# A change to a kernel

A Trainium2 kernel in raw Bass. Each change is traced through the code before it is run; then its result is given, and at the end why.

## The inputs

From the reference program:

~~~python
kernel_name = 'mk_metaformer_d2_conv_nhwc768_r4_f30307'
~~~

The reference program's inputs, by name, type and shape:

~~~text
x: float32 [4, 32, 32, 192]
L0_conv_qkv_w: float32 [576, 192]
L0_conv_qkv_b: float32 [576]
L0_conv_proj_w: float32 [192, 192]
L0_conv_proj_b: float32 [192]
L0_conv_rel_pos_h: float32 [63, 16]
L0_conv_rel_pos_w: float32 [63, 16]
L0_ffn_gate_w: float32 [8, 192]
L0_ffn_gate_bank: float32 [8, 192, 384]
L0_ffn_up_bank: float32 [8, 192, 384]
L0_ffn_down_bank: float32 [8, 384, 192]
L1_conv_qkv_w: float32 [576, 192]
L1_conv_qkv_b: float32 [576]
L1_conv_proj_w: float32 [192, 192]
L1_conv_proj_b: float32 [192]
L1_conv_rel_pos_h: float32 [63, 16]
L1_conv_rel_pos_w: float32 [63, 16]
L1_ffn_ln1_g: float32 [192]
L1_ffn_ln1_b: float32 [192]
L1_ffn_in_w: float32 [576, 192]
L1_ffn_in_b: float32 [576]
L1_ffn_out_w: float32 [192, 192]
L1_ffn_out_b: float32 [192]
L1_ffn_mlp_w1: float32 [192, 768]
L1_ffn_mlp_b1: float32 [768]
L1_ffn_mlp_w2: float32 [768, 192]
L1_ffn_mlp_b2: float32 [192]
L1_ffn_ln2_g: float32 [192]
L1_ffn_ln2_b: float32 [192]
L1_ffn_gate_w: float32 [4, 192]
L1_ffn_gate_b: float32 [4]
L1_ffn_exp_w1: float32 [4, 192, 768]
L1_ffn_exp_b1: float32 [4, 768]
L1_ffn_exp_w2: float32 [4, 768, 192]
L1_ffn_exp_b2: float32 [4, 192]
~~~

## The kernel

This version passes the check below. Parts that the changes do not touch are left out, as marked.

~~~python
from contextlib import ExitStack
import numpy as np
import concourse.bass as bass
from concourse import mybir
F32 = mybir.dt.float32
F16 = mybir.dt.float16
U32 = mybir.dt.uint32
ALU = mybir.AluOpType
ACT = mybir.ActivationFunctionType
AX = mybir.AxisListType
B, SIDE, C, NH, HD = 4, 32, 192, 12, 16
L = SIDE * SIDE
T = B * L
P = 128
TILES = T // P
CHUNK = 512
C0, C1 = P, C - P
GROUPS = 3
GH = NH // GROUPS
GW = GH * HD
KT = L // P
QSIDE = SIDE // 2
Q = QSIDE * QSIDE
PAIRS = B * NH // 2
RING = 3
R_REL = 0
R_QK = 64
R_MAX = 96
R_LOW = 97
R_END = R_LOW + HD
QUARTERS = 4
def ts(i, n):
    return bass.ts(i, n)
class Pool:
# ... lines 35 to 47 left out
    def sb(self, name, width, dt=F32, parts=P):
        return self.stack.enter_context(self.nc.sbuf_tensor(f"{self.name}_{name}", [parts, width], dt))
    def ps(self, name, width=CHUNK):
        return self.stack.enter_context(self.nc.psum_tensor(f"{self.name}_{name}", [P, width], F32))
    def sem(self, name):
        s = self.stack.enter_context(self.nc.semaphore(f"{self.name}_{name}"))
        self.sems.append(s)
        return s
def linker(engine, sem):
    count = [0]
    def link(ins):
        count[0] += 1
        ins.then_inc(sem, 1)
        engine.wait_ge(sem, count[0])
    return link
def layer_norm(nc, name, src, eps, store=None, turned_to=None, gain=None, shift=None, ident=None, parts=None):
    with Pool(nc, name) as m:
        st = m.sb("stats", TILES * 6)
        mean, mdiff, vsum, var, std, rstd = (m.sb(n, TILES) for n in ("mean", "mdiff", "vsum", "var", "std", "rstd"))
        s_stats, s_chain, s_std = m.sem("stats"), m.sem("chain"), m.sem("std")
        s_ready = m.sem("ready")
        s_norm, s_turned, s_evac = m.sem("norm"), m.sem("turned"), m.sem("evac")
        s_stored = m.sem("stored")
        s_hi, s_lo, s_f32 = m.sem("hi"), m.sem("lo"), m.sem("f32")
# ... lines 72 to 75 left out
        with nc.Block() as block:
            @block.vector
            def _(dve):
                with dve.Fori(0, TILES // 8) as it:
                    for j in range(8):
                        t = it * 8 + j
                        dve.bn_stats(st[:, ts(t, 6)], src[:, ts(t, C)]).then_inc(s_stats, 1)
# ... lines 83 to 99 left out
                if store is not None:
                    with dve.Fori(0, TILES // 8) as it:
                        for j in range(8):
                            t = it * 8 + j
                            dve.tensor_scalar(store[:, ts(t, C)], src[:, ts(t, C)], mean[:, ts(t, 1)],
                                              rstd[:, ts(t, 1)], ALU.subtract, ALU.mult).then_inc(s_stored, 1)
                    dve.wait_ge(s_stored, TILES)
                else:
                    dve.sem_inc(s_turned, 2)
                    with dve.Fori(0, TILES // 8) as it:
                        for u in range(2):
                            dve.wait_ge(s_turned, it * 2 + (u + 1))
                            for j in range(4):
                                t = it * 8 + (4 * u + j)
                                dve.tensor_scalar(nrm[u][:, j * C:(j + 1) * C], src[:, ts(t, C)],
                                                  mean[:, ts(t, 1)], rstd[:, ts(t, 1)],
                                                  ALU.subtract, ALU.mult).then_inc(s_norm, 1)
                    if parts is not None:
                        xa_hi, xa_lo, xb = parts
                        with dve.Fori(0, TILES // 8) as it:
                            for u in range(2):
                                dve.wait_ge(s_evac, it * 4 + (2 * u + 6))
                                cols = ts(it * 2 + u, CHUNK)
# ... lines 123 to 128 left out
            def _(act):
# ... lines 130 to 133 left out
                with act.Fori(0, TILES // 8) as it:
                    for u in range(2):
                        act.wait_ge(s_turned, it * 2 + (u + 3))
                        cols = ts(it * 2 + u, CHUNK)
# ... lines 138 to 150 left out
            def _(pe):
# ... lines 152 to 154 left out
                with pe.Fori(0, TILES // 8) as it:
                    for u in range(2):
                        pe.wait_ge(s_norm, it * 8 + (4 * u + 4))
                        pe.wait_ge(s_evac, it * 4 + (2 * u + 2))
                        for j in range(4):
                            pe.transpose(t0[u][:, j * P:(j + 1) * P], nrm[u][:, j * C:j * C + C0], ident)
                            ins = pe.transpose(t1[u][0:C1, j * P:(j + 1) * P],
                                               nrm[u][:, j * C + C0:(j + 1) * C], ident)
                        ins.then_inc(s_turned, 1)
def qkv(nc, name, xt, vt, w, scratch):
    rel = "rel_h" in w
    with Pool(nc, name) as m:
# ... lines 167 to 170 left out
        hi = [m.sb(f"hi{u}", L, F16) for u in range(2)]
        lo = [m.sb(f"lo{u}", L, F16) for u in range(2)]
        qp = [m.ps(f"qp{u}") for u in range(2)]
        vp = [m.ps(f"vp{u}") for u in range(2)]
        rp = [m.ps(f"rp{u}") for u in range(2)]
        s_w, s_tab, s_init, s_tabs = m.sem("w"), m.sem("tab"), m.sem("init"), m.sem("tabs")
        s_qk, s_qt, s_hi, s_lo = m.sem("qk"), m.sem("qt"), m.sem("hi"), m.sem("lo")
        s_st = [m.sem(f"st{u}") for u in range(2)]
        s_v, s_vt = m.sem("v"), m.sem("vt")
        s_rel, s_rhi, s_rlo = m.sem("rel"), m.sem("rhi"), m.sem("rlo")
        s_rst = [m.sem(f"rst{u}") for u in range(2)]
        if rel:
# ... lines 183 to 187 left out
        vt4 = vt[:, :].rearrange("p (a k f) -> p a k f", a=PAIRS, k=KT)
        with nc.Block() as block:
            @block.sync
            def _(sp):
# ... lines 192 to 196 left out
                sp.dma_start(bv[:, :], w["bv"].broadcast_to([P, C])).then_inc(s_w, 16)
                if rel:
# ... lines 199 to 202 left out
                with sp.Fori(0, 2) as it:
                    for g2 in range(6):
# ... lines 205 to 208 left out
                        row = (it * 6 + g2) * GH
                        for s in range(2):
                            for part, buf in enumerate((hi[u], lo[u])):
                                sp.dma_start(scratch["qk"][s, bass.ds(row, GH), part, :, :],
                                             buf[GW * s:GW * (s + 1), :]).then_inc(s_st[u], 16)
                if rel:
                    for g in range(GROUPS):
                        for k in range(2):
                            sp.wait_ge(s_rlo, g * 16 + (8 * k + 8 + 2))
                            for b in range(B):
                                for part, buf in enumerate((rhi[k], rlo[k])):
                                    for half in range(2):
                                        rows = scratch["rel"][g * GH + b * NH:(g + 1) * GH + b * NH, k, half, part]
                                        sp.dma_start(rows.rearrange("h r n -> r h n"),
                                                     buf[C1 * half:C1 * (half + 1), b * L:(b + 1) * L]
                                                     ).then_inc(s_rst[k], 16)
                for u in range(2):
                    sp.wait_ge(s_st[u], 64 * 7)
                    if rel:
                        sp.wait_ge(s_rst[u], 256 * (GROUPS + 1))
            @block.gpsimd
            def _(pool):
                pool.memset(scale[0:GW, :], float(HD) ** -0.5).then_inc(s_init, 1)
                pool.memset(scale[GW:P, :], 1.0).then_inc(s_init, 1)
                with pool.Fori(0, 2) as it:
                    for g2 in range(6):
                        u = g2 % 2
                        pool.wait_ge(s_st[u], it * 192 + (g2 // 2 + 1) * 64)
                        for half in range(2):
                            n = it * 12 + (2 * g2 + half)
                            pool.wait_ge(s_hi, n + 1)
                            cols = bass.ds((it * 2 + g2 // 3) * L + ((g2 % 3) * T + half * CHUNK), CHUNK)
                            pool.tensor_tensor(lo[u][:, half * CHUNK:(half + 1) * CHUNK], qt[:, cols],
                                               hi[u][:, half * CHUNK:(half + 1) * CHUNK],
                                               ALU.subtract).then_inc(s_lo, 1)
            @block.tensor
            def _(pe):
                pe.wait_ge(s_w, 6 * 16)
                pe.sem_inc(s_qt, 2)
                with pe.Fori(0, 2) as it:
                    for g2 in range(6):
                        g = g2 % 3
                        for half in range(2):
                            n = it * 12 + (2 * g2 + half)
                            cols = bass.ds((it * 2 + g2 // 3) * L + half * CHUNK, CHUNK)
                            pe.wait_ge(s_qt, n + 1)
                            pe.matmul(qp[half][:, :], wqk[0][:, g * P:(g + 1) * P], xt[0][:, cols],
                                      start=True, stop=False)
                            pe.matmul(qp[half][:, :], wqk[1][:, g * P:(g + 1) * P], xt[1][0:C1, cols],
                                      start=False, stop=True).then_inc(s_qk, 1)
                for t in range(TILES):
                    if t >= 2:
                        pe.wait_ge(s_vt, t - 1)
                    pe.matmul(vp[t % 2][:, 0:C], xt[0][:, t * P:(t + 1) * P], wv[0][:, :], start=True, stop=False)
                    pe.matmul(vp[t % 2][:, 0:C], xt[1][0:C1, t * P:(t + 1) * P], wv[1][:, :],
                              start=False, stop=True).then_inc(s_v, 1)
                if not rel:
                    return
                pe.wait_ge(s_tabs, 4)
                pe.wait_ge(s_qt, 24 + 2)
                pe.sem_inc(s_rlo, 2)
                with pe.Fori(0, GROUPS) as g:
                    for k in range(2):
                        for qq in range(8):
                            pe.wait_ge(s_rlo, g * 16 + (8 * k + qq + 1))
                            for j in range(4):
                                r = 4 * qq + j
                                table = tab[k][:, (SIDE - 1 - r) * GH:(2 * SIDE - 1 - r) * GH]
                                q = qt[:, ts(g, T)]
                                if k == 0:
                                    q = q.rearrange("p (b u w r c) -> p u r b w c", b=B, u=2, w=2, r=QSIDE)[
                                        :, r // QSIDE, r % QSIDE]
                                    out = rp[qq % 2][:, :].rearrange("p (b w j c) -> p j b w c", b=B, w=2, j=4)[:, j]
                                else:
                                    q = q.rearrange("p (n w r c) -> p w c n r", w=2, r=QSIDE, c=QSIDE)[
                                        :, r // QSIDE, r % QSIDE]
                                    out = rp[qq % 2][:, j * P:(j + 1) * P].rearrange("p (n r) -> p n r", r=QSIDE)
                                ins = pe.matmul(out, table, q, start=True, stop=True)
                            ins.then_inc(s_rel, 1)
            @block.vector
            def _(dve):
                if rel:
                    dve.wait_ge(s_tab, 9 * 16)
                    for k in range(2):
                        dims = [GW, 2 * SIDE - 1, GH]
                        dve.memset(tab[k][GW:P, :], 0.0).then_inc(s_tabs, 1)
                        dve.tensor_tensor(tab[k][0:GW, :].rearrange("p (i h) -> p i h", h=GH),
                                          raw[k][:, :].unsqueeze(2).broadcast_to(dims),
                                          own[:, :].unsqueeze(1).broadcast_to(dims), ALU.mult).then_inc(s_tabs, 1)
                dve.wait_ge(s_w, 6 * 16)
                dve.wait_ge(s_init, 2)
                with dve.Fori(0, 2) as it:
                    for g2 in range(6):
                        for half in range(2):
                            n = it * 12 + (2 * g2 + half)
                            dve.wait_ge(s_qk, n + 1)
                            cols = bass.ds((it * 2 + g2 // 3) * L + ((g2 % 3) * T + half * CHUNK), CHUNK)
                            dve.tensor_scalar(qt[:, cols], qp[half][:, :], bqk[:, g2 % 3:g2 % 3 + 1],
                                              scale[:, 0:1], ALU.add, ALU.mult).then_inc(s_qt, 1)
                for t in range(TILES):
                    dve.wait_ge(s_v, t + 1)
                    b, kt = t // KT, t % KT
                    dve.tensor_tensor(vt4[:, NH // 2 * b:NH // 2 * (b + 1), kt, :],
                                      vp[t % 2][:, 0:C].rearrange("p (g f) -> p g f", f=2 * HD),
                                      bv[:, :].rearrange("p (g f) -> p g f", f=2 * HD),
                                      ALU.add).then_inc(s_vt, 1)
                dve.wait_ge(s_vt, TILES)
                if not rel:
                    return
                with dve.Fori(0, GROUPS) as g:
                    for k in range(2):
                        for qq in range(8):
                            n = g * 16 + (8 * k + qq)
                            dve.wait_ge(s_rhi, n + 1)
                            src, out, high = rel_views(rp[qq % 2], rlo[k], rhi[k], k, qq)
                            dve.tensor_tensor(out, src, high, ALU.subtract).then_inc(s_rlo, 1)
            @block.scalar
            def _(act):
                for u in range(2):
                    act.sem_inc(s_st[u], 64)
                with act.Fori(0, 2) as it:
                    for g2 in range(6):
                        u = g2 % 2
                        act.wait_ge(s_st[u], it * 192 + (g2 // 2 + 1) * 64)
                        act.wait_ge(s_lo, it * 12 + 2 * g2) if g2 else None
                        for half in range(2):
                            n = it * 12 + (2 * g2 + half)
                            act.wait_ge(s_qt, n + 3)
                            cols = bass.ds((it * 2 + g2 // 3) * L + ((g2 % 3) * T + half * CHUNK), CHUNK)
                            act.activation(hi[u][:, half * CHUNK:(half + 1) * CHUNK], qt[:, cols],
                                           ACT.Identity).then_inc(s_hi, 1)
                if not rel:
                    return
                for k in range(2):
                    act.sem_inc(s_rst[k], 256)
                with act.Fori(0, GROUPS) as g:
                    for k in range(2):
                        act.wait_ge(s_rst[k], g * 256 + 256)
                        for qq in range(8):
                            n = g * 16 + (8 * k + qq)
                            act.wait_ge(s_rel, n + 1)
                            src, out, _ = rel_views(rp[qq % 2], rhi[k], rhi[k], k, qq)
                            act.activation(out, src, ACT.Identity).then_inc(s_rhi, 1)
def rel_views(bank, part, high, k, qq):
    half, first = qq // 4, qq % 4 * 4
    if k == 0:
        src = bank[:, :].rearrange("p (b w x) -> p b w x", b=B, w=2)
        where = [t[:, :].rearrange("p (b u w x) -> p u b w x", b=B, u=2, w=2)[
            :, half, :, :, first * QSIDE:(first + 4) * QSIDE] for t in (part, high)]
    else:
        src = bank[:, :].rearrange("p (j n r) -> p j n r", j=4, r=QSIDE)
        where = [t[:, :].rearrange("p (n w r c) -> p w c n r", w=2, r=QSIDE, c=QSIDE)[
            :, half, first:first + 4, :, :] for t in (part, high)]
    return src, where[0], where[1]
def attention(nc, name, vt, rel, scratch, hot, ident16, room=None):
    with Pool(nc, name) as m:
        versions = QUARTERS if rel else 1
        qa = room or [m.sb(f"qa{u}", 2 * L, F16) for u in range(RING)]
        ka = [m.sb(f"ka{u}", 2 * L, F16) for u in range(RING)]
        vs = [m.sb(f"vs{u}", 2 * KT * 32) for u in range(RING)]
        osb = [m.sb(f"o{u}", CHUNK) for u in range(RING)]
        pr = [[m.sb(f"p{h}{k}", L) for k in range(2)] for h in range(2)]
        mx = m.sb("mx", 2 * KT * 2)
        m32, m16 = m.sb("m32", 2 * KT), m.sb("m16", 2 * KT, F16)
        sps = [m.ps(f"s{h}", L) for h in range(2)]
        mps = [m.ps(f"m{k}") for k in range(3)]
        ops = m.ps("o")
        s_const, s_ones = m.sem("const"), m.sem("ones")
        s_ld = [m.sem(f"ld{u}") for u in range(RING)]
        s_vs, s_mm, s_mx = m.sem("vs"), m.sem("maxprod"), m.sem("maxima")
        s_chain = m.sem("chain")
        s_m16, s_row, s_qm = m.sem("m16"), m.sem("maxrow"), m.sem("qamax")
        s_s, s_e, s_pv = m.sem("scores"), m.sem("exp"), m.sem("pv")
        s_o, s_qv = m.sem("out"), m.sem("qaversions")
        s_st = [m.sem(f"st{u}") for u in range(RING)]
        LOADS = 3 + (2 * 7 if rel else 3)
        MAXES = 2 * 2 * KT
        ONES = 2 * RING + (0 if rel else 2 * RING)
        def queries(h, version, first, count):
            at = (h * versions + version) * L + first
            return slice(at, at + count)
        def load(sp, pair, u):
            heads = bass.ds(pair * 2, 2)
            for part, row in ((0, R_QK), (1, R_QK + HD), (0, R_LOW)):
                sp.dma_start(ka[u][row:row + HD, :].rearrange("p (h n) -> p h n", h=2),
                             scratch["qk"][1, heads, part, :, :].rearrange("h r n -> r h n")).then_inc(s_ld[u], 16)
            if not rel:
                for part, row in ((0, R_QK), (0, R_QK + HD), (1, R_LOW)):
                    sp.dma_start(qa[u][row:row + HD, :].rearrange("p (h n) -> p h n", h=2),
                                 scratch["qk"][0, heads, part, :, :].rearrange("h r n -> r h n")
                                 ).then_inc(s_ld[u], 16)
                return
            for h in range(2):
                head = bass.ds(pair * 2 + h, 1)
                to = qa[u][:, h * versions * L:(h + 1) * versions * L]
                for part, row in ((0, R_QK), (0, R_QK + HD), (1, R_LOW)):
                    src = scratch["qk"][0, head, part, :, :].rearrange("a r n -> (a r) n").unsqueeze(1)
                    sp.dma_start(to[row:row + HD, :].rearrange("p (v n) -> p v n", v=versions),
                                 src.broadcast_to([HD, versions, L])).then_inc(s_ld[u], 16)
                for k in range(2):
                    for half in range(2):
                        row = R_REL + 2 * QSIDE * k
                        src = scratch["rel"][head, k, half].rearrange("a p r n -> (a p r) n").unsqueeze(1)
# ... lines 412 to 417 stand in the diff
        items, PLAN = [(1, n) for n in range(EARLY, MAXES)] + [(2, n) for n in range(EARLY)], []
        for kt in range(KT):
            PLAN.append([[items.pop(0) for _ in range(c)] for c in counts[kt]])
            if kt == ROW0:
                PLAN[kt][2].append((1, "row", 0))
            if kt == KT - 1:
                PLAN[kt][2].append((1, "row", 1))
        assert not items
        USES = [item for steps in PLAN for step in steps for item in step]
        START = ([(0, n) for n in range(22)] + [(0, "row", 0)] + [(0, n) for n in range(22, MAXES)]
                 + [(i[0] - 1,) + i[1:] for i in USES[-EARLY - 1:]])
        def free(item, pair):
            if item[1] == "row":
                return s_qm, (pair + item[0]) * 4 + (2 * item[2] + 2)
            return s_mx, (pair + item[0]) * MAXES + (item[1] + 1)
        def use_bank(pe, pair, pos, item, u, skip=()):
            started = pair is None
            g = pos if started else len(START) + len(USES) * u + pos
            before = pos - 3
            if started:
                if before >= 0:
                    pe.wait_ge(*free(START[before], 0))
            else:
                while before >= 0 and USES[before][0] in skip:
                    before -= 3
                pe.wait_ge(*free(USES[before], pair if before >= 0 else pair - 1))
            bank, q = mps[g % 3], 0 if started else pair
            v = (u + item[0]) % RING
            if item[1] == "row":
                h = item[2]
                pe.wait_ge(s_m16, (q + item[0]) * 2 + (h + 1))
                for j in range(KT):
                    half = j // 4
                    ins = pe.matmul(bank[32 * half:32 * half + 1, (j % 4) * P:(j % 4 + 1) * P],
                                    m16[:, h * KT + j:h * KT + j + 1], ident16, start=True, stop=True)
                ins.then_inc(s_row, 1)
            else:
                n = item[1]
                h, qi, c = n // 16, n // 2 % 8, n % 2
                w = CHUNK // 2 if rel else CHUNK
                for i in range(CHUNK // w):
                    k0 = c * CHUNK + i * w
                    ins = pe.matmul(bank[:, i * w:(i + 1) * w],
                                    qa[v][0:R_MAX, queries(h, k0 // Q if rel else 0, qi * P, P)],
                                    ka[v][0:R_MAX, h * L + k0:h * L + k0 + w], start=True, stop=True)
                ins.then_inc(s_mm, 1)
        def score(pe, pair, u, h, kt, first=False):
            if kt == 0:
                pe.wait_ge(s_qm, pair * 4 + (2 * h + 2))
            if not first:
# ... lines 468 to 474 stand in the diff
                                qa[u][0:R_END, queries(h, version, c * CHUNK, CHUNK)], start=True, stop=True)
            ins.then_inc(s_s, 1)
        def weigh(pe, pair, u, kt):
            pe.wait_ge(s_e, pair * 16 + (2 * kt + 2))
            if kt == 0:
                pe.wait_ge(s_vs, pair * 2 + 2)
                pe.wait_ge(s_o, pair + 1)
            for h in range(2):
                for c in range(2):
                    row = 32 * (2 * h + c)
                    ins = pe.matmul(ops[row:row + 32, :], vs[u][:, (h * KT + kt) * 32:(h * KT + kt + 1) * 32],
                                    pr[h][kt % 2][:, c * CHUNK:(c + 1) * CHUNK], start=kt == 0, stop=kt == KT - 1)
            ins.then_inc(s_pv, 1)
        def pe_pair(pe, turn, pair, u, skip=()):
            pos = 0
            def maxima(steps):
                nonlocal pos
                for item in steps:
                    if item[0] not in skip:
                        if item == USES[len(USES) - EARLY - 1]:
                            pe.wait_ge(s_ld[(u + 2) % RING], (turn + (u + 2) // RING + 1) * (16 * LOADS))
                        use_bank(pe, pair, pos, item, u, skip)
                    pos += 1
            for kt in range(KT):
                if kt:
                    score(pe, pair, u, 0, kt)
                maxima(PLAN[kt][0])
                if kt:
                    score(pe, pair, u, 1, kt)
                maxima(PLAN[kt][1])
                if kt:
                    weigh(pe, pair, u, kt - 1)
                if kt == KT - 1 and 1 not in skip:
                    score(pe, pair + 1, (u + 1) % RING, 0, 0)
                maxima(PLAN[kt][2])
            weigh(pe, pair, u, KT - 1)
# ... lines 511 to 514 left out
            return mps[(len(START) + len(USES) * u + USES.index(item)) % 3]
        def dve_max(dve, pair, n, bank):
            dve.wait_ge(s_mm, pair * MAXES + (n + 1))
            dve.tensor_reduce(mx[:, n:n + 1], bank[:, :], AX.X, ALU.max).then_inc(s_mx, 1)
            if n % 16 < 15:
                return
            h = n // 16
            dve.wait_ge(s_mx, pair * MAXES + (n + 1))
            dve.tensor_reduce(m32[:, h * KT:(h + 1) * KT],
                              mx[:, 16 * h:16 * h + 16].rearrange("p (q c) -> p q c", c=2),
                              AX.X, ALU.max).then_inc(s_chain, 1)
            dve.wait_ge(s_chain, pair * 2 + (h + 1))
            dve.tensor_scalar(m16[:, h * KT:(h + 1) * KT], m32[:, h * KT:(h + 1) * KT], -1.0, None,
                              ALU.mult).then_inc(s_m16, 1)
        def act_row(act, pair, u, h, bank):
            act.wait_ge(s_row, pair * 2 + (h + 1))
            for half in range(2):
                act.activation(qa[u][R_MAX:R_MAX + 1, queries(h, 0, half * CHUNK, CHUNK)],
                               bank[32 * half:32 * half + 1, :], ACT.Copy).then_inc(s_qm, 1)
        def dve_pair(dve, pair, u, skip=()):
            for item in USES:
                if item[0] not in skip and item[1] != "row":
                    dve_max(dve, pair + item[0], item[1], bank_of(u, item))
        def stage_values(pool, pair, u):
            src = vt[:, ts(pair, KT * 2 * HD)].rearrange("p (k f) -> p k f", k=KT)
            for h in range(2):
                dst = vs[u][:, h * KT * 32:(h + 1) * KT * 32].rearrange("p (k f) -> p k f", k=KT)
                pool.tensor_copy(dst[:, :, 0:HD], src[:, :, h * HD:(h + 1) * HD]).then_inc(s_vs, 1)
        LAST = PAIRS // RING - 1
        LATE = [()] * (RING - 2) + [(2,), (1, 2)]
        with nc.Block() as block:
            @block.sync
            def _(sp):
                if rel:
                    for u in range(RING):
                        for h in range(2):
# ... lines 551 to 587 stand in the diff
                    pe.wait_ge(s_const, 2 * RING * 16)
                pe.wait_ge(s_ones, ONES)
                pe.wait_ge(s_ld[0], 16 * LOADS)
                for pos, item in enumerate(START):
                    if item == (1, 0):
                        pe.wait_ge(s_ld[1], 16 * LOADS)
                    use_bank(pe, None, pos, item, 0)
                score(pe, 0, 0, 0, 0, first=True)
                score(pe, 0, 0, 1, 0, first=True)
                with pe.Fori(0, LAST) as it:
                    for u in range(RING):
                        pe_pair(pe, it, it * RING + u, u)
                for u in range(RING):
                    pe_pair(pe, LAST, LAST * RING + u, u, LATE[u])
            @block.vector
            def _(dve):
                for u in range(RING):
                    ones = vs[u][:, :].rearrange("p (k f) -> p k f", f=32)
                    dve.memset(ones[:, :, HD:32], 1.0).then_inc(s_ones, 1)
                    dve.memset(ka[u][R_MAX:R_MAX + 1, :], 1.0).then_inc(s_ones, 1)
                    if not rel:
                        for buf in (qa, ka):
                            dve.memset(buf[u][R_REL:R_QK, :], 0.0).then_inc(s_ones, 1)
                for u in range(RING):
                    dve.sem_inc(s_st[u], 16)
                dve.sem_inc(s_o, 1)
                for pos, item in enumerate(START):
                    if item[1] != "row":
                        dve_max(dve, item[0], item[1], mps[pos % 3])
                with dve.Fori(0, LAST) as it:
                    for u in range(RING):
                        dve_pair(dve, it * RING + u, u)
                for u in range(RING):
                    dve_pair(dve, LAST * RING + u, u, LATE[u])
            @block.scalar
            def _(act):
# ... lines 624 to 628 left out
                def sums(turn, pair, u):
                    act.wait_ge(s_pv, pair * KT + KT)
                    act.wait_ge(s_st[u], (turn + 1) * 16)
                    act.activation(osb[u][:, :], ops[:, :], ACT.Copy).then_inc(s_o, 1)
                def store(pair, u):
                    act.wait_ge(s_o, pair + 2)
                    act.dma_start(scratch["o"][bass.ds(pair, 1)].rearrange("a p n -> (a p) n"),
                                  osb[u][:, :]).then_inc(s_st[u], 16)
                def act_pair(turn, pair, u, first=False, last=False):
# ... lines 638 to 640 left out
                    for kt in range(KT):
# ... lines 642 to 646 left out
                        if kt == ROW0 and not last:
                            act_row(act, pair + 1, (u + 1) % RING, 0, bank_of(u, (1, "row", 0)))
                    if not last:
                        act_row(act, pair + 1, (u + 1) % RING, 1, bank_of(u, (1, "row", 1)))
                for h in range(2):
                    act_row(act, 0, 0, h, mps[START.index((0, "row", h)) % 3])
# ... lines 653 to 659 left out
                sums(LAST, PAIRS - 1, RING - 1)
                store(PAIRS - 1, RING - 1)
                for u in range(RING):
                    act.wait_ge(s_st[u], 16 * (PAIRS // RING + 1))
def project(nc, name, res, w, b, scratch):
    with Pool(nc, name) as m:
        z = m.sb("z", CHUNK)
        rz = m.sb("rz", CHUNK)
        pw = [m.sb("pw0", C), m.sb("pw1", C, parts=C1)]
        bias = m.sb("bias", C)
        num = [[m.sb(f"num{k}{u}", CHUNK, parts=(C0, C1)[k]) for k in range(2)] for u in range(2)]
        inv = [[m.sb(f"inv{k}{u}", CHUNK, parts=(C0, C1)[k]) for k in range(2)] for u in range(2)]
        yp = [m.ps(f"y{u}") for u in range(2)]
        s_w, s_z, s_rz, s_rzst = m.sem("w"), m.sem("z"), m.sem("rz"), m.sem("rzst")
        s_ld = [m.sem(f"ld{u}") for u in range(2)]
        s_at, s_y, s_add, s_bias, s_used = m.sem("at"), m.sem("y"), m.sem("add"), m.sem("bias"), m.sem("used")
# ... lines 676 to 678 left out
        with nc.Block() as block:
            @block.sync
            def _(sp):
                sp.dma_start(z[0:2 * B * NH, :], zrows).then_inc(s_z, 16)
                sp.dma_start(pw[0][:, :], w[0:C0, :]).then_inc(s_w, 16)
                sp.dma_start(pw[1][:, :], w[C0:C, :]).then_inc(s_w, 16)
                sp.dma_start(bias[:, :], b.broadcast_to([P, C])).then_inc(s_w, 16)
                sp.wait_ge(s_rz, 1)
                sp.dma_start(scratch["rz"], rz[0:2 * B * NH, :]).then_inc(s_rzst, 16)
                sp.wait_ge(s_rzst, 16)
                sp.sem_inc(s_used, 8)
                with sp.Fori(0, B) as bt:
                    for u in range(2):
                        sp.wait_ge(s_used, bt * 8 + (4 * u + 4))
                        for k, (h0, n) in enumerate(((0, 8), (8, 4))):
                            rows = bass.ds(bt * NH + h0, n)
                            sp.dma_start(num[u][k][:, :], heads[rows, u, 0:HD, :]).then_inc(s_ld[u], 16)
                            sp.dma_start(inv[u][k][:, :],
                                         zheads[rows, u, :].unsqueeze(1).broadcast_to([n, HD, CHUNK])
                                         ).then_inc(s_ld[u], 16)
            @block.vector
            def _(dve):
                dve.wait_ge(s_z, 16)
                dve.reciprocal(rz[0:2 * B * NH, :], z[0:2 * B * NH, :]).then_inc(s_rz, 1)
                dve.wait_ge(s_w, 3 * 16)
                dve.tensor_tensor(res[:, :].rearrange("p (t f) -> p t f", t=TILES),
                                  res[:, :].rearrange("p (t f) -> p t f", t=TILES),
                                  bias[:, :].unsqueeze(1).broadcast_to([P, TILES, C]), ALU.add).then_inc(s_bias, 1)
                dve.wait_ge(s_bias, 1)
                with dve.Fori(0, B) as bt:
# ... lines 709 to 719 left out
            def _(pe):
                pe.wait_ge(s_w, 3 * 16)
                pe.sem_inc(s_add, 2)
                with pe.Fori(0, B) as bt:
                    for u in range(2):
                        pe.wait_ge(s_at, bt * 4 + (2 * u + 2))
                        for t in range(4):
                            n = bt * 8 + (4 * u + t)
                            pe.wait_ge(s_add, n + 1)
                            for k in range(2):
                                ins = pe.matmul(yp[t % 2][:, 0:C], num[u][k][:, t * P:(t + 1) * P], pw[k][:, :],
                                                start=k == 0, stop=k == 1)
                            ins.then_inc(s_y, 1)
# ... lines 733 to 737 left out
def gates(nc, name, xt, gate_w, experts, comb, iota, gate_b=None, add_bias=None):
    E8 = 8
    with Pool(nc, name) as m:
# ... lines 741 to 745 left out
        s_w, s_l, s_chain, s_exp, s_x = m.sem("w"), m.sem("l"), m.sem("chain"), m.sem("exp"), m.sem("x")
        s_acc, s_top = m.sem("acc"), m.sem("top")
# ... lines 748 to 750 left out
        def wide(t):
            return t[:, :].unsqueeze(2).broadcast_to([P, TILES, E8])
        loads = 2 + (gate_b is not None) + (add_bias is not None)
        with nc.Block() as block:
            @block.sync
            def _(sp):
                sp.dma_start(gw[0][:, :], gate_w[0:C0, :]).then_inc(s_w, 16)
                sp.dma_start(gw[1][:, :], gate_w[C0:C, :]).then_inc(s_w, 16)
                if gate_b is not None:
                    sp.dma_start(gb[:, :], gate_b.broadcast_to([P, experts])).then_inc(s_w, 16)
                if add_bias is not None:
                    sp.dma_start(b2[:, :], add_bias[1].broadcast_to([P, experts * C])).then_inc(s_w, 16)
            @block.tensor
            def _(pe):
                pe.wait_ge(s_w, loads * 16)
                for t in range(TILES):
                    for k, n in enumerate((C0, C1)):
                        ins = pe.matmul(lp[:, t * E8:t * E8 + experts], xt[k][0:n, t * P:(t + 1) * P], gw[k][:, :],
                                        start=k == 0, stop=k == 1)
                ins.then_inc(s_l, 1)
            @block.vector
            def _(dve):
# ... lines 773 to 785 left out
                else:
                    link(dve.memset(lg[:, :], -3.0e38))
                    link(dve.tensor_tensor(cube(lg)[:, :, 0:experts], psum,
                                           gb[:, :].unsqueeze(1).broadcast_to([P, TILES, experts]), ALU.add))
# ... lines 790 to 812 left out
                experts_of = iota.unsqueeze(1).broadcast_to([P, TILES, E8])
                for k, wk in enumerate((w0, w1)):
                    dst = comb if k == 0 else pick
                    which = cube(idxf)[:, :, k:k + 1].broadcast_to([P, TILES, E8])
                    link(dve.tensor_tensor(cube(dst), experts_of, which, ALU.is_equal))
                    link(dve.tensor_tensor(cube(dst), cube(dst), wide(wk), ALU.mult))
# ... lines 819 to 833 left out
            def _(act):
                act.wait_ge(s_x, 1)
                src = lg if gate_b is None else w1
                act.activation(src[:, :], src[:, :], ACT.Exp).then_inc(s_exp, 1)
W_SCALE = 64.0
def feed_forward(nc, name, parts, res, blocks, mt, w_up, w_down, gate_bank=None, b_up=None, comb=None,
# ... lines 840 to 842 left out
    turns = T // CHUNK // per_turn
# ... lines 844 to 850 left out
    with Pool(nc, name) as m:
# ... lines 852 to 860 left out
        h = [m.sb(f"h{u}", mt * CHUNK) for u in range(2)]
        s_buf = [m.sb(f"s{u}", CHUNK) for u in range(2)] if gated else None
        ups = [[m.ps(f"u{i}{k}") for i in range(nm)] for k in range(ring)]
        yps = [[m.ps(f"y{u}{k}") for k in range(2)] for u in range(2)]
        s_raw = [m.sem(f"raw{r}") for r in range(2)]
        s_wh, s_wl, s_b, s_wd = m.sem("wh"), m.sem("wl"), m.sem("b"), m.sem("wd")
        s_up, s_s, s_h = m.sem("up"), m.sem("s"), m.sem("h")
        s_down, s_y, s_bias = m.sem("down"), m.sem("y"), m.sem("bias")
# ... lines 869 to 875 left out
        with nc.Block() as block:
            @block.sync
            def _(sp):
                if b_up is not None:
                    sp.dma_start(bu[:, :], b_up).then_inc(s_b, 16)
                if b_down is not None:
                    sp.dma_start(bd[:, :], b_down.broadcast_to([P, C])).then_inc(s_b, 16)
                for blk in range(blocks):
# ... lines 884 to 886 left out
                    for i, src in enumerate(mats):
                        sp.dma_start(raw_a[r][i][:, :], src[0:C0, cut(blk)]).then_inc(s_raw[r], 16)
                        for half in range(2):
                            sp.dma_start(raw_b[r][i][C1 * half:C1 * (half + 1), :],
                                         src[C0:C, cut(blk)]).then_inc(s_raw[r], 16)
# ... lines 892 to 898 left out
            def _(pe):
                def rise(it, c, blk, first):
                    cols = ts(it * per_turn + c, CHUNK)
                    if first and c == 0:
                        pe.wait_ge(s_wl, 2 * nm * (blk + 1))
                    for k in range(mt):
# ... lines 905 to 907 left out
                        for i in range(nm):
                            bank = ups[n % ring][i][:, :]
                            pe.matmul(bank, ah[i][:, w], xa_hi[:, cols], start=True, stop=False)
                            pe.matmul(bank, al[i][:, w], xa_hi[:, cols], start=False, stop=False)
                            pe.matmul(bank, ah[i][:, w], xa_lo[:, cols], start=False, stop=False)
                            pe.matmul(bank, bh[i][:, w], xb[:, cols], start=False, stop=False)
                            ins = pe.matmul(bank, bl[i][:, w], xb[0:C1, cols], start=False, stop=True)
                        ins.then_inc(s_up, 1)
                def fall(it, c, blk, first):
# ... lines 917 to 921 left out
                    for t in range(4):
                        for k in range(mt):
                            ins = pe.matmul(yps[q % 2][t // 2][:, (t % 2) * C:(t % 2 + 1) * C],
                                            h[q % 2][:, k * CHUNK + t * P:k * CHUNK + (t + 1) * P],
                                            down[:, (blk * mt + k) * C:(blk * mt + k + 1) * C],
                                            start=k == 0, stop=k == mt - 1)
                    ins.then_inc(s_down, 1)
# ... lines 929 to 941 left out
            def _(act):
# ... lines 943 to 948 left out
                def one_turn(it, first):
                    for c in range(per_turn):
                        for blk in range(blocks):
# ... lines 952 to 956 left out
                            for k in range(mt):
# ... lines 958 to 964 left out
                                else:
                                    act.activation(h[q % 2][:, k * CHUNK:(k + 1) * CHUNK], ups[i % ring][0][:, :],
# ... lines 967 to 975 left out
            def _(dve):
# ... lines 977 to 983 left out
                def collect(it, c, blk):
# ... lines 985 to 987 left out
                    for t in range(4):
                        tile = (it * per_turn + c) * 4 + t
                        y = yps[q % 2][t // 2][:, (t % 2) * C:(t % 2 + 1) * C]
                        dst = res[:, ts(tile, C)]
                        if comb is None:
                            ins = dve.tensor_tensor(dst, y, dst, ALU.add)
                        else:
                            ins = dve.scalar_tensor_tensor(out=dst, in0=y, scalar=comb[:, bass.ds(tile * 8 + blk, 1)],
                                                           in1=dst, op0=ALU.mult, op1=ALU.add)
                    ins.then_inc(s_y, 1)
                def one_turn(it, first):
                    last = None
                    for c in range(per_turn):
                        for blk in range(blocks):
# ... lines 1002 to 1004 left out
                            if gated:
                                dve.wait_ge(s_down, block_no(it, c, blk) + 1)
                                for k in range(mt):
# ... lines 1008 to 1010 left out
                                    dve.scalar_tensor_tensor(out=h[q % 2][:, k * CHUNK:(k + 1) * CHUNK],
# ... lines 1012 to 1019 left out
                if bd is not None:
                    dve.wait_ge(s_b, n_b * 16)
                    dve.tensor_tensor(res[:, :].rearrange("p (t f) -> p t f", t=TILES),
                                      res[:, :].rearrange("p (t f) -> p t f", t=TILES),
                                      bd[:, :].unsqueeze(1).broadcast_to([P, TILES, C]), ALU.add).then_inc(s_bias, 1)
# ... lines 1025 to 1028 left out
                dve.wait_ge(s_y, T // CHUNK * blocks + 2)
def turn(nc, name, src, parts, ident):
    xa_hi, xa_lo, xb = parts
    with Pool(nc, name) as m:
        t0 = [m.ps(f"t0{u}") for u in range(2)]
        t1 = [m.ps(f"t1{u}") for u in range(2)]
        s_t, s_hi, s_lo = m.sem("turned"), m.sem("hi"), m.sem("lo")
        with nc.Block() as block:
            @block.tensor
            def _(pe):
                for n in range(TILES // 4):
                    if n >= 2:
                        pe.wait_ge(s_lo, 2 * n - 2)
                    for j in range(4):
                        t = 4 * n + j
                        pe.transpose(t0[n % 2][:, j * P:(j + 1) * P], src[:, t * C:t * C + C0], ident)
                        ins = pe.transpose(t1[n % 2][0:C1, j * P:(j + 1) * P], src[:, t * C + C0:(t + 1) * C], ident)
                    ins.then_inc(s_t, 1)
            @block.scalar
            def _(act):
                for n in range(TILES // 4):
                    act.wait_ge(s_t, n + 1)
                    cols = slice(n * CHUNK, (n + 1) * CHUNK)
# ... lines 1052 to 1054 left out
            def _(dve):
                for n in range(TILES // 4):
                    cols = slice(n * CHUNK, (n + 1) * CHUNK)
# ... lines 1058 to 1061 left out
def build(nc, a, out, stop=99):
    with ExitStack() as ctx:
        def sb(name, width, dt=F32, parts=P):
            return ctx.enter_context(nc.sbuf_tensor(name, [parts, width], dt))
# ... lines 1066 to 1072 left out
        scratch = {
            "qk": nc.dram_tensor("qk_parts", [2, B * NH, 2, HD, L], F16, kind="Internal").ap(),
            "rel": nc.dram_tensor("rel_parts", [B * NH, 2, 2, 2, QSIDE, L], F16, kind="Internal").ap(),
            "o": nc.dram_tensor("o_sums", [B * NH // 2, P, CHUNK], F32, kind="Internal").ap(),
            "rz": nc.dram_tensor("rz_rows", [2 * B * NH, CHUNK], F32, kind="Internal").ap(),
        }
        with Pool(nc, "start") as m:
            s_in = m.sem("in")
            with nc.Block() as block:
                @block.sync
                def _(sp):
# ... lines 1084 to 1087 left out
                    sp.dma_start(iota[:, :], a["iota"].broadcast_to([P, 8])).then_inc(s_in, 16)
# ... lines 1089 to 1123 left out
        with Pool(nc, "end") as m:
            s_sum, s_out = m.sem("sum"), m.sem("out")
# ... lines 1126 to 1148 left out
def host_arrays(inputs):
    i = {k: np.asarray(v) for k, v in inputs.items()}
    a = {"x": i["x"].reshape(B, 2, QSIDE, 2, QSIDE, C).transpose(0, 1, 3, 2, 4, 5).reshape(T, C)}
# ... lines 1152 to 1175 left out
    token = np.arange(L)
    row, column = (np.equal.outer(np.arange(QSIDE), t) for t in (token % Q // QSIDE, token % QSIDE))
    a["hot"] = np.concatenate([row, row, column, column]).astype(np.float16)
    return {k: np.ascontiguousarray(v) for k, v in a.items()}
def kernel(**inputs):
# ... lines 1181 to 1189 left out
    quarters = r.results[0]["out_x"].reshape(B, 2, 2, QSIDE, QSIDE, C)
    return quarters.transpose(0, 1, 3, 2, 4, 5).reshape(B, SIDE, SIDE, C)
~~~

## The check

Each version is built for the chip and then run in the instruction-level simulator with its race detector on. The run must end, and the outputs must be finite and agree with the reference within bounds. A version can fail by a data race, a semaphore race, a deadlock, NaN or inf, wrong values, a read of memory that it has not written, or a refusal by the build. The simulator fills memory that was never written with NaN and refuses most reads of bytes that still belong to an earlier tile.

## Change 1, to the kernel above

~~~diff
--- before.py
+++ after.py
@@ -412,6 +412,12 @@
                         dst = to[row:row + 2 * QSIDE, :].rearrange("p (u w n) -> p u w n", u=2, w=2)
                         dst = dst[:, half, :, :] if k == 0 else dst[:, :, half, :]
                         sp.dma_start(dst, src.broadcast_to([2 * QSIDE, 2, L])).then_inc(s_ld[u], 16)
+        def spread_rows(sp, pair, u):
+            for h in range(2 if rel else 0):
+                sp.wait_ge(s_qm, pair * 4 + (2 * h + 2))
+                at = qa[u][R_MAX:R_MAX + 1, h * versions * L:(h + 1) * versions * L]
+                sp.dma_start(at[:, L:].rearrange("p (v n) -> p v n", n=L),
+                             at[:, 0:L].unsqueeze(1).broadcast_to([1, versions - 1, L])).then_inc(s_qv, 16)
         EARLY = 6
         counts = [(2, 0, 0, 0)] + (KT - 2) * [(1, 1, 2, 0)] + [(1, 1, 2, 2)]
         ROW0 = 4
@@ -468,7 +474,7 @@
                 pe.wait_ge(s_e, pair * 16 + (2 * kt + h - 1))
             version = kt * P // Q if rel else 0
             if rel and kt == Q // P:
-                pe.wait_ge(s_qv, pair * 2 + (h + 1))
+                pe.wait_ge(s_qv, pair * 32 + (16 * h + 16))
             kcol = slice(h * L + kt * P, h * L + (kt + 1) * P)
             for c in range(2):
                 ins = pe.matmul(sps[h][:, c * CHUNK:(c + 1) * CHUNK], ka[u][0:R_END, kcol],
@@ -551,37 +557,22 @@
                             sp.dma_start(ka[u][R_REL:R_QK, h * L:(h + 1) * L], hot).then_inc(s_const, 16)
                 for u in range(RING):
                     load(sp, u, u)
+                for u in range(RING - 1):
+                    spread_rows(sp, u, u)
                 with sp.Fori(1, PAIRS // RING) as it:
                     for u in range(RING):
                         sp.wait_ge(s_s, it * (16 * RING) + 16 * (u + 1 - RING))
                         load(sp, it * RING + u, u)
+                        spread_rows(sp, it * RING + (u - 1), (u - 1) % RING)
+                spread_rows(sp, PAIRS - 1, RING - 1)
             @block.gpsimd
             def _(pool):
-                def values_copied(pair):
-                    return 2 * (RING if isinstance(pair, int) else pair + 1)
-                def spread_rows(pair, u):
-                    for h in range(2):
-                        pool.wait_ge(s_qm, pair * 4 + (2 * h + 2))
-                        if h:
-                            pool.wait_ge(s_qv, pair * 2 + 1)
-                        else:
-                            pool.wait_ge(s_vs, values_copied(pair))
-                        at = qa[u][R_MAX:R_MAX + 1, h * versions * L:(h + 1) * versions * L]
-                        pool.tensor_copy(at[:, L:].rearrange("p (v n) -> p v n", n=L),
-                                         at[:, 0:L].unsqueeze(1).broadcast_to([1, versions - 1, L])
-                                         ).then_inc(s_qv, 1)
                 for u in range(RING):
                     stage_values(pool, u, u)
-                for u in range(RING if rel else 0):
-                    spread_rows(u, u)
                 with pool.Fori(1, PAIRS // RING) as it:
                     for u in range(RING):
                         pool.wait_ge(s_pv, it * (KT * RING) + KT * (u + 1 - RING))
-                        if rel:
-                            pool.wait_ge(s_qv, it * (2 * RING) + 2 * u)
                         stage_values(pool, it * RING + u, u)
-                        if rel:
-                            spread_rows(it * RING + u, u)
             @block.tensor
             def _(pe):
                 if rel:
~~~

### Trace

1. Diff, in order.
 - A new `spread_rows(sp, pair, u)`: for h in 0, 1 it waits on `s_qm`, then issues one DMA from row 96 of `qa[u]`, columns 0:L of head h, to columns L:4L, `.then_inc(s_qv, 16)`.
 - `score`: the `s_qv` threshold goes from `pair * 2 + (h + 1)` to `pair * 32 + (16 * h + 16)`.
 - Sync queue: spreads for pairs 0 and 1 ahead of the loop, one spread behind each load inside it, and pair 23 after it.
 - GpSimd queue: the copying `spread_rows` goes, with its waits on `s_vs`, `s_qm` and `s_qv`. `stage_values` and the `s_pv` wait stay.

2. Coverage. PAIRS = 4*12/2 = 24 and RING = 3, so `it` runs 1..7. Ahead of the loop: pairs 0, 1 in slots 0, 1. Trip it=1: u=0 gives pair 2, slot (0-1)%3 = 2; u=1 gives pair 3, slot 0; u=2 gives pair 4, slot 1. Middle trip it=4 gives pairs 11, 12, 13 in slots 2, 0, 1. Trip it=7 gives pairs 20, 21, 22. The tail gives 23 in slot 2. Each pair occurs once in slot pair%3, so no row is left unspread.

3. Operand legality. Source and destination are both SBUF fp16 on one partition, viewed as [1, 3, 1024]. The source repeats through a zero step; the destination names each element once. No cast occurs, so an SP-issued DMA is allowed. Columns 0:L and L:4L of a head are disjoint. Dim 0 carries the single partition and later dims step inside its row, so the address is right.

4. Can the sync queue deadlock? The spread for pair 1 needs `s_qm` >= 8, which ACT reaches after `act_row(act, pair + 1, ..., 1, ...)` at the end of pair 0. For pair 0 the PE needs loads 0, 1 and 2, all issued before any spread. Load 3 then waits for `s_s` >= 48 + 16*(1-3) = 16, all scores of pair 0. The PE asks for load 3 late in pair 1, ahead of its (2, n) items. Spread 2 sits behind load 3 and needs `s_qm` >= 12, the end of pair 1. Load 4 sits behind spread 2 and is asked for late in pair 2, while spread 2 is asked for at kt=2 of pair 2. The same pattern at it=4: load 12, spread 11, load 13, each needed in that order. Pair 23: spread 23 needs `s_qm` >= 96, given by the row products in pair 22. There is no cycle.

5. Does a load collide with a spread in flight? The loads write rows 0:64, 64:96 and 97:113 of `qa`; the spread touches row 96 alone. The maxima read `0:R_MAX`, rows 0:96, exclusive of 96. Only `act_row` and `score` share row 96, so the remaining question is ordering with those.

6. Removed Pool waits. With the copies gone, Pool only reads `vt` and writes `vs[u]`. Reuse is guarded by `pool.wait_ge(s_pv, it * (KT * RING) + KT * (u + 1 - RING))`: at it=1, u=0 that is 24 - 16 = 8, all products of pair 0. The PE waits for `s_vs` >= pair*2 + 2, two increments per pair. Those counts are untouched, and the removed `s_vs` wait only protected the removed spread path. This part closes.

7. Source of the spread. Each `act_row` gives 2 increments of `s_qm`. For pair 0, h=0 the wait is 2, for h=1 it is 4. At pair 5 they are 22 and 24. Each DMA therefore starts after both halves of its source row are written.

8. Completion of the spread. Can different increments meet a wait on `s_qv`? For pair 0: SP passes `s_qm` >= 2, issues DMA A (h=0, +16), passes `s_qm` >= 4, issues DMA B (h=1, +16). The waits between A and B name ACT's work only; nothing waits for A. The removed Pool version had `if h: pool.wait_ge(s_qv, pair * 2 + 1)` at this place, and that wait is gone with the block. The PE at kt = Q//P = 2, h=0 waits for `s_qv` >= 16, and at h=1 for 32.

9. The Trainium skill's DMA page says completion is not FIFO per issuing engine, and that two DMAs in flight sharing one semaphore can meet an intermediate threshold with each other's increments. Here 16 can come from B alone or from parts of both. By that page's rule for HWDGE, the slowest non-size-1 dim is 3, so k = 3 and 13 increments are posted at once per DMA; A and B together post 26 before any data lands. The wait for 16 then passes while `qa[0]` row 96, columns 1024:4096, may still be unwritten, and `score` reads `qa[u][0:R_END, ...]` across it.

10. Does another path order A ahead of B? B's issue depends on `s_qm` reaching 4 for pair 0. ACT gets there from START's row 1 product, and START contains no `s_qv` wait. For a later pair p+1, A is released at kt=4 of pair p and B after kt=7 of pair p; the PE's wait for pair p's `s_qv`, at kt=2, is already passed by then. Time usually separates A and B there, but no wait does. The suspicion holds for every pair.

11. Across pairs: pair 1's A needs the row product at kt=4 of pair 0, which follows the PE's wait for 32 at kt=2. So B of pair 0 is complete before A of pair 1. Only the two heads of one pair mix. That same total wait orders the spread's reads ahead of the `act_row` three pairs later.

12. Elsewhere in `attention` a shared DMA semaphore is awaited at the group's total: `s_ld` at multiples of 16 * LOADS, `s_const` at 2 * RING * 16. The half-way threshold 32*pair + 16 is awaited with both of its DMAs possibly outstanding.

13. Forecast: the loop order, slots and operands close. The wait on `s_qv` for h=0 can be met by increments of either head's DMA, independent of timing luck when the detector examines ordering. The unordered read of row 96 is a consequence of the same gap and would be the second way to report it. A semaphore race is expected first.

Verdict before the run: it fails with a semaphore race (chance of passing: 8 in 100).

### Result

The version failed with a semaphore race.

~~~text
SemaphoreRace: PE (I-2888) waits for semaphore $145 c0att_qaversions >= 16, which can be met by SP (I-2303) (incremented it to 16) and also by SP (I-2305) (incremented it to 32): on hardware the wait may pass after either.
~~~

## Trying a fix

Steps 8 and 9 found it: $145 is `s_qv`, and I-2303 and I-2305 are likely pair 0's two spreads, taking it to 16 and 32. The repair must keep the second DMA's increments behind the first's full count; one wait in `spread_rows` does so.

~~~diff
--- before.py
+++ after.py
@@ -416,4 +416,6 @@
             for h in range(2 if rel else 0):
                 sp.wait_ge(s_qm, pair * 4 + (2 * h + 2))
+                if h:
+                    sp.wait_ge(s_qv, pair * 32 + 16)
                 at = qa[u][R_MAX:R_MAX + 1, h * versions * L:(h + 1) * versions * L]
                 sp.dma_start(at[:, L:].rearrange("p (v n) -> p v n", n=L),
~~~

Head 1's DMA is now issued only after head 0's 16 increments, so 32 * pair + 16 counts one known set. The next pair's first spread already follows the PE's wait for 32 * pair + 32, through the row product and `s_qm`. The new wait asks only for a DMA already issued, so no cycle arises. What remains is a second fault, such as an unordered access to row 96, hidden by the first; that seems unlikely. Chance of passing: 88 in 100.

The patched version passed the check.

The run confirms that one wait on the sync queue removes the message and ends without deadlock or wrong values; the patched version was not run on a chip. It cures the fault, since the second copy is issued only once the first has landed, and the spreads stay on the sync queue. It gives up any overlap of a pair's two copies, an order their data does not need, and can hold the next load behind the first copy. The "must" of the try is too strong: a wait of the PE for `pair * 32 + 32` at h=0, or a semaphore for each head, would also leave no doubt about which copy a count names. The check found no fault elsewhere.

## Why change 1 failed

The deciding rule is in the Trainium skill's "DMA: Bandwidth & Descriptors": two DMAs in flight sharing one semaphore can meet a threshold before the first has landed. Before the change `if h: pool.wait_ge(s_qv, pair * 2 + 1)` kept the copies apart. With that wait gone, a chip could read row 96 of `qa[0]`, head 0, version 1, at kt=2 too early; the wait at h=1 precedes any read of versions 2 and 3; not run.

The trace in hindsight. Step 8 decided it, by noticing that the waits between the two copies name ACT's work only and that the Pool wait on `s_qv` went with its block. Step 9 holds: its figures recount as k = 3, 16 - 3 = 13 immediate increments per DMA, 26 for two, above the threshold 16. Step 11 rightly confined the mixing to the two heads of one pair, which is why one wait between them suffices: increments that come after the counted ones cannot stand in for them. The simulator pass of the patched version agrees with steps 2 to 6 on slots, operands and queue order, for the checker. The claim in step 10 for every later pair rests on the code, not on a run of its own.

To carry over. Where two DMAs share one semaphore and a wait counts only the first, look for an order that puts the second's increments after the first's full count or after that wait; if there is neither, a threshold below their joint total does not show that either has landed.
